# A change to a kernel

A Trainium2 kernel in raw Bass. Each change is traced through the code before it is run; then its result is given, and at the end why.

## The inputs

From the reference program:

~~~python
kernel_name = 'mk_cond_resid_d4_seqx_r2_4a7519'
~~~

The reference program's inputs, by name, type and shape:

~~~text
x: float32 [16, 512, 512]
cond_1024: float32 [16, 512]
itok_BxS_2_50255: int32 [16, 512]
L0_cond_conv_b: float32 [512]
L0_cond_Wp: float32 [512, 128]
L0_cond_bp: float32 [128]
L0_cond_Ws: float32 [512, 64]
L0_cond_bs: float32 [64]
L0_cond_A_log: float32 [64]
L0_cond_dt_log: float32 [64]
L0_cond_Wo: float32 [64, 512]
L0_cond_bo: float32 [512]
L1_cond_Wx: float32 [512, 2048]
L1_cond_Wh: float32 [512, 2048]
L1_cond_b: float32 [2048]
L2_cond_time_maa_k: float32 [512]
L2_cond_time_maa_r: float32 [512]
L2_cond_w_recept: float32 [512, 512]
L2_cond_w_key: float32 [16, 512, 1024]
L2_cond_w_value: float32 [16, 1024, 512]
~~~

## The kernel

This version passes the check below. Parts that the changes do not touch are left out, as marked.

~~~python
from contextlib import ExitStack
import concourse.bass as bass
from concourse import mybir
F32 = mybir.dt.float32
I32 = mybir.dt.int32
F32R = mybir.dt.float32r
ALU = mybir.AluOpType
ACT = mybir.ActivationFunctionType
AX = mybir.AxisListType
P = 128
B, T, D = 16, 512, 512
KD = D // P
H = 512
N_STATE = 64
TAPS = 16
NTOK = B * T
STEPS = 8
TILE = STEPS * B
NTILE = T // STEPS
HALO = (TAPS - 1) * B
WIN = HALO + TILE
# ... lines 22 to 24 left out
CAP = max(4, NTOK // E)
GCOLS = 4 * P
# ... lines 27 to 29 left out
HASH = 5099 % E
class Carver:
    SLAB = 212800
    def __init__(self, nc, ctx):
        self.nc, self.top, self.last, self.made = nc, 0, 0, 0
        self.base = -(-nc.sbuf_base // 32) * 32
        ctx.enter_context(nc.sbuf_tensor("slab", [P, self.SLAB // 4], F32))
    def __call__(self, *shape, dt=F32, at=None):
        size = 4
        for n in shape:
            size *= n
        self.last = self.top if at is None else at
        if at is None:
            self.top += -(-size // 32) * 32
        assert self.top <= self.SLAB, self.top
        self.made += 1
# ... lines 46 to 51 stand in the diff
    y_d = nc.dram_tensor("expert_out_scratch", (E * CAP + 1, D), F32, kind="Internal").ap()
    with ExitStack() as ctx:
        carve = Carver(nc, ctx)
        banks = [ctx.enter_context(nc.psum_tensor(f"bank{i}", [P, 512], F32)) for i in range(8)]
        ident = carve(P)
        cond = carve(KD, B)
        slot = carve(NTILE).bitcast(I32)
        keep = dict(ident=ident, cond=cond, slot=slot)
# ... lines 60 to 66 stand in the diff
        expert_phase(nc, ctx, ins, carve, banks, keep, rows_d, y_d)
        carve.top = base
        mask_phase(nc, ctx, ins, carve, banks, keep, x2_d, r_d, y_d, out)
def route_phase(nc, ctx, ins, carve, banks, keep, slot_d, rows_d, y_d):
    SEG = NTOK // P
    ident, cond, slot = keep["ident"], keep["cond"], keep["slot"]
    zeros = carve(4 * D)
    ids = carve(SEG).bitcast(I32)
    hashed = carve(SEG).bitcast(I32)
    expert = carve(SEG)
    expert_no = carve(E, SEG)
    slot_base = carve(E, SEG)
    onehot = carve(E, SEG)
    segment = carve(E, SEG)
    count = carve(E, SEG)
    before = carve(P)
# ... lines 83 to 85 left out
    psum_off = banks[0]
    def sem(name):
        return ctx.enter_context(nc.semaphore(name))
# ... lines 89 to 93 left out
    with nc.Block() as block:
        @block.sync
        def _(sp):
            sp.dma_start(ids, ins["ids"]).then_inc(ids_landed, 16)
            sp.dma_start(cond, ins["condT"]).then_inc(cond_landed, 16)
# ... lines 99 to 102 left out
            sp.dma_start(y_d[E * CAP:E * CAP + 1, :], zeros[0:1, 0:D]).then_inc(zero_stored, 16)
# ... lines 104 to 106 left out
            src = slot_d.rearrange("(b c t) -> t b c", b=B, t=STEPS)
            for t in range(STEPS):
                sp.dma_start(slot[t * B:(t + 1) * B, :], src[t], allow_slow_non_contiguous=True).then_inc(slots_landed, 16)
            sp.wait_ge(slots_landed, 16 * STEPS)
# ... lines 111 to 113 left out
        def _(pool):
# ... lines 115 to 123 left out
            nc.gpsimd.affine_select(out=ident, in_=ident, compare_op=ALU.not_equal, fill=1.0, base=0,
                                    pattern=[[-1, P]], channel_multiplier=1).then_inc(consts, 1)
            nc.gpsimd.affine_select(out=before, in_=before, compare_op=ALU.is_ge, fill=1.0, base=0,
                                    pattern=[[-1, P]], channel_multiplier=1).then_inc(consts, 1)
# ... lines 128 to 135 left out
        def _(dve):
# ... lines 137 to 140 left out
            v.tensor_scalar(ids, hashed, float(HASH), None, ALU.mult).then_inc(steps, 1)
# ... lines 142 to 148 left out
                            ALU.is_equal).then_inc(steps, 1)
            dve.wait_ge(steps, 5)
            v.tensor_tensor_scan(count.rearrange("p e i -> p (e i)"), segment.rearrange("p e i -> p (e i)"),
                                 onehot.rearrange("p e i -> p (e i)"), 0.0, ALU.mult, ALU.add).then_inc(steps, 1)
            dve.wait_ge(offsets_made, 1)
            v.tensor_copy(offset, psum_off[:, 0:E]).then_inc(steps, 1)
            dve.wait_ge(steps, 7)
            v.tensor_tensor(count, count, offset.unsqueeze(2).broadcast_to([P, E, SEG]),
                            ALU.add).then_inc(steps, 1)
            dve.wait_ge(steps, 8)
            v.scalar_tensor_tensor(out=onehot, in0=count, scalar=float(CAP), in1=onehot, op0=ALU.is_le,
                                   op1=ALU.mult).then_inc(steps, 1)
            v.tensor_tensor(count, count, slot_base, ALU.add).then_inc(steps, 1)
            dve.wait_ge(steps, 10)
            v.tensor_tensor(count, count, onehot, ALU.mult).then_inc(steps, 1)
            dve.wait_ge(steps, 11)
# ... lines 165 to 213 stand in the diff
        with eng.Fori(1, NLOOP) as pair:
            body(2 * pair, pair, 0, 3)
# ... lines 216 to 349 stand in the diff
                a(z_abs, proj_ps[0:N_STATE, 0:TILE], ACT.Abs, bias=bp_b).then_inc(s["soft_abs"], 1)
            def soft_last(n):
                act.wait_ge(s["soft_abs"], n + 1)
# ... lines 353 to 358 stand in the diff
            act.wait_ge(s["small_ready"], 2)
            for i in range(2):
                a(scratch[:, i:i + 1], scratch[:, i:i + 1], ACT.Exp, scale=-1.0).then_inc(s["soft_exp"], 1)
# ... lines 362 to 397 stand in the diff
                        else:
                            dve.wait_ge(s["conv_done"], KD * TAPS * n + KD * (i - 1) + k + 1)
                            v.scalar_tensor_tensor(out=conv[par][:, k, :], in0=src, scalar=taps[:, k, i:i + 1],
                                                   in1=conv[par][:, k, :], op0=ALU.mult,
                                                   op1=ALU.add).then_inc(s["conv_done"], 1)
            def scan(n):
                dve.wait_ge(s["soft_ready"], n + 1)
                v.tensor_tensor(drive_b, z_relu, z_ln, ALU.add).then_inc(s["bt_ready"], 1)
                dve.wait_ge(s["bt_ready"], n + 1)
                dve.wait_ge(s["u_done"], n + 1)
                v.scalar_tensor_tensor(out=drive.rearrange("p b t -> p t b"),
                                       in0=u_ps[0:N_STATE, 0:TILE].rearrange("p (t b) -> p t b", b=B),
                                       scalar=bs, in1=drive_b.rearrange("p (t b) -> p t b", b=B), op0=ALU.add,
                                       op1=ALU.mult).then_inc(s["drive_ready"], 1)
                dve.wait_ge(s["drive_ready"], n + 1)
                v.scalar_tensor_tensor(out=drive[:, :, 0], in0=state[:, :, STEPS - 1], scalar=decay,
                                       in1=drive[:, :, 0], op0=ALU.mult, op1=ALU.add).then_inc(s["carry_added"], 1)
                dve.wait_ge(s["carry_added"], n + 1)
                v.tensor_tensor_scan(state.rearrange("p b t -> p (b t)"), decays.rearrange("p b t -> p (b t)"),
                                     drive.rearrange("p b t -> p (b t)"), 0.0, ALU.mult,
# ... lines 418 to 440 stand in the diff
                                   op1=ALU.add).then_inc(s["small_ready"], 1)
            v.scalar_tensor_tensor(out=scratch[:, 2:3], in0=a_log, scalar=0.0, in1=scratch[:, 1:2], op0=ALU.max,
                                   op1=ALU.add).then_inc(s["small_ready"], 1)
            dve.wait_ge(s["small_ready"], 6)
            v.tensor_tensor(scratch[:, 3:4], delta, scratch[:, 2:3], ALU.mult).then_inc(s["small_ready"], 1)
# ... lines 446 to 485 stand in the diff
            tiles(dve, tile)
def mix_phase(nc, ctx, ins, carve, banks, keep, x2_d, r_d, rows_d):
    ident, cond, slot = keep["ident"], keep["cond"], keep["slot"]
    wr = carve(KD, D)
    maa_k, maa_r = carve(KD), carve(KD)
    win = [carve(KD, B + MIX) for _ in range(2)]
    shift = [carve(KD, MIX) for _ in range(2)]
    xk = [carve(KD, MIX) for _ in range(2)]
    xr = [carve(KD, MIX) for _ in range(2)]
    gate = [carve(KD, MIX) for _ in range(2)]
    rows = [carve(SUB, D) for _ in range(2)]
    index = [[carve(1).bitcast(I32) for _ in range(SUB)] for _ in range(2)]
    r_ps, t_ps = banks[0:4], banks[4:8]
    names = ["weights_landed", "halo_ready", "shift_ready", "xk_ready", "xr_ready", "r_summed", "gate_ready",
             "rows_turned", "rows_ready", "index_ready", "passed"]
    s = {n: ctx.enter_context(nc.semaphore("mx_" + n)) for n in names}
    landed, gate_stored, scattered = ([ctx.enter_context(nc.semaphore(f"mx_{n}{i}")) for i in range(2)]
                                      for n in ("x2_landed", "gate_stored", "scattered"))
    def tiles(eng, body):
        body(0, 0, 0, True)
        body(1, 0, 1, True)
        with eng.Fori(1, NMIX // 2) as pair:
            body(2 * pair, pair, 0, False)
            body(2 * pair + 1, pair, 1, False)
    x2v, rv = x2_d.rearrange("c p n -> p c n"), r_d.rearrange("c p n -> p c n")
    with nc.Block() as block:
        @block.sync
        def _(sp):
            sp.dma_start(wr, ins["wr"]).then_inc(s["weights_landed"], 16)
            sp.dma_start(maa_k, ins["maa_k"]).then_inc(s["weights_landed"], 16)
            sp.dma_start(maa_r, ins["maa_r"]).then_inc(s["weights_landed"], 16)
            def tile(n, pair, par, first):
                if not first:
                    sp.wait_ge(s["xr_ready"], KD * (n - 1))
                if first and par == 0:
                    sp.dma_start(win[0][:, :, B:], x2v[:, :, 0:MIX]).then_inc(landed[0], 16)
                else:
                    sp.dma_start(win[par], x2v[:, :, bass.ds(n * MIX - B, B + MIX)]).then_inc(landed[par], 16)
# ... lines 524 to 527 left out
        def _(pool):
            nc.gpsimd.tensor_copy(win[0][:, :, 0:B], cond).then_inc(s["halo_ready"], 1)
            def tile(n, pair, par, first):
                if not first:
                    pool.wait_ge(scattered[par], 16 * SUB * pair)
                    pool.sem_inc(s["passed"], 1)
# ... lines 534 to 537 left out
                for u in range(SUB):
                    pool.wait_ge(s["rows_ready"], SUB * n + u + 1)
                    pool.sem_inc(s["passed"], 1)
# ... lines 541 to 548 left out
        def _(pe):
            pe.wait_ge(s["weights_landed"], 48)
            def tile(n, pair, par, first):
                for u in range(SUB):
# ... lines 553 to 555 left out
                    for k in range(KD):
                        last = nc.tensor.transpose(t_ps[u][:, k * P:(k + 1) * P], xk[par][:, k, u * P:(u + 1) * P],
                                                   ident)
                    last.then_inc(s["rows_turned"], 1)
                pe.wait_ge(s["xr_ready"], KD * (n + 1))
                for m in range(KD):
                    if not (first and par == 0):
                        pe.wait_ge(s["gate_ready"], KD * n + m - KD + 1)
                    for k in range(KD):
                        last = nc.tensor.matmul(r_ps[m][:, :], wr[:, k, m * P:(m + 1) * P], xr[par][:, k, :],
                                                start=k == 0, stop=k == KD - 1)
                    last.then_inc(s["r_summed"], 1)
            tiles(pe, tile)
        @block.scalar
        def _(act):
            def tile(n, pair, par, first):
                if not first:
                    act.wait_ge(scattered[par], 16 * SUB * pair)
                for u in range(SUB):
                    act.wait_ge(s["rows_turned"], SUB * n + u + 1)
                    nc.scalar.activation(rows[par][:, u, :], t_ps[u][:, :], ACT.Copy).then_inc(s["rows_ready"], 1)
                if not first:
                    act.wait_ge(gate_stored[par], 16 * pair)
# ... lines 579 to 605 left out
def split_products(nc, out, left, right, first, last):
    nc.tensor.matmul(out, left[0], right[0], start=first, stop=False)
    nc.tensor.matmul(out, left[0], right[1], start=False, stop=False)
    return nc.tensor.matmul(out, left[1], right[0], start=False, stop=last)
def expert_phase(nc, ctx, ins, carve, banks, keep, rows_d, y_d):
# ... lines 611 to 636 left out
    def later(e, n):
        return not (isinstance(e, int) and e < n)
    def is_last(e):
        return isinstance(e, int) and e == E - 1
    with nc.Block() as block:
        @block.sync
        def _(sp):
            def load_rows(e, par):
                if later(e, 2):
                    sp.wait_ge(s["turned"], KD * (e - 1))
                src = rows_d[bass.ds(e * CAP, CAP), :].rearrange("(a p) d -> p a d", p=P)
# ... lines 648 to 669 left out
        def _(pe):
            def turn(e, par):
                pe.wait_ge(landed[par], 16 * (e // 2 + 1) if isinstance(e, int) else 8 * (e - par) + 16)
                for k in range(KD):
                    if later(e, 1) or k >= 2:
                        pe.wait_ge(s["xT_ready"], KD * e + k - 1)
                    for a in range(NS):
                        last = nc.tensor.transpose(t_ps[k % 2][:, a * P:(a + 1) * P],
# ... lines 678 to 680 left out
            def one(e, par):
                pe.wait_ge(s["wk_ready"], KD * (e + 1))
                pe.wait_ge(s["xT_ready"], KD * (e + 1))
                for f in range(KF):
                    if later(e, 1) or f >= 4:
                        pe.wait_ge(s["relu_ready"], KF * e + f - 3)
                    cols = slice(f * P, (f + 1) * P)
                    for k in range(KD):
                        last = split_products(nc, h_ps[f % 4][:, :], (wk_hi[:, k, cols], wk_lo[:, k, cols]),
# ... lines 690 to 695 left out
                for a in range(NS):
                    if later(e, 1) or a >= 2:
                        pe.wait_ge(s["y_ready"], NS * e + a - 1)
                    cols = slice(a * P, (a + 1) * P)
                    for f in range(KF):
                        last = split_products(nc, y_ps[a % 2][:, :], (hid_hi[:, f, cols], hid_lo[:, f, cols]),
# ... lines 702 to 770 left out
def mask_phase(nc, ctx, ins, carve, banks, keep, x2_d, r_d, y_d, out):
    ident, cond, slot = keep["ident"], keep["cond"], keep["slot"]
# ... lines 773 to 801 left out
    def units(eng, body):
        for par in range(2):
# ... lines 804 to 807 left out
        for par in range(2):
# ... lines 809 to 814 left out
    with nc.Block() as block:
        @block.sync
        def _(sp):
# ... lines 818 to 823 left out
            def unit(u, par, pair, kind):
# ... lines 825 to 830 left out
        def _(pool):
# ... lines 832 to 837 left out
            def tile(n, quad, i, first):
# ... lines 839 to 843 left out
                pool.sem_inc(s["passed"], 1)
# ... lines 845 to 848 left out
            def unit(u, par, pair, kind):
                pool.wait_ge(s["masked_ready"], u + 1)
                if kind != "first":
                    pool.wait_ge(stored[par], 16 * pair)
# ... lines 853 to 856 left out
        def _(pe):
            def tile(n, quad, i, first):
# ... lines 859 to 861 left out
                for k in range(KD):
                    last = nc.tensor.transpose(t_ps[i % 2][:, k * P:(k + 1) * P], rows[i][:, k * P:(k + 1) * P], ident)
                last.then_inc(s["turned"], 1)
            tiles(pe, tile)
        @block.scalar
        def _(act):
            act.wait_ge(s["places_made"], 4)
            act.wait_ge(s["x3_ready"], NTILE)
# ... lines 870 to 874 left out
            def unit(u, par, pair, kind):
# ... lines 876 to 886 left out
        def _(dve):
            v = nc.vector
            def tile(n, quad, i, first):
                par = i % 2
                dve.wait_ge(s["turned"], n + 1)
                dve.wait_ge(landed[par], 32 * (2 * quad + i // 2 + 1))
                v.tensor_tensor(gated[par].rearrange("p c n -> p (c n)"), t_ps[par][:, :],
                                gate[par].rearrange("p c n -> p (c n)"), ALU.mult).then_inc(s["gated_ready"], 1)
                dve.wait_ge(s["gated_ready"], n + 1)
                for k in range(KD):
                    dst = x3[:, k, :, bass.ds(n * STEPS, STEPS)].rearrange("p b t -> p t b")
                    last = v.tensor_tensor(dst, gated[par][:, k, :].rearrange("p (t b) -> p t b", b=B),
                                           x2[par][:, k, :].rearrange("p (t b) -> p t b", b=B), ALU.add)
                last.then_inc(s["x3_ready"], 1)
            tiles(dve, tile)
            dve.wait_ge(s["x3_ready"], NTILE)
            dve.wait_ge(s["places_made"], 4)
            def invert(u, par):
                c = slice(par, par + 1)
                dve.wait_ge(s["abs_ready"], u + 1)
                v.tensor_scalar(half[:, c], total[:, c], 0.5, None, ALU.mult).then_inc(s["half_ready"], 1)
                dve.wait_ge(s["half_ready"], u + 1)
                v.reciprocal(inv[:, c], half[:, c]).then_inc(s["inv_ready"], 1)
            def unit(u, par, pair, kind):
# ... lines 911 to 914 left out
                v.tensor_scalar(rv[:, c], rcol, -0.001, None, ALU.add).then_inc(s["rv_ready"], 1)
                dve.wait_ge(s["pi_ready"], u + 1)
                v.tensor_tensor_scan(cum, ones, pi[par], 0.0, ALU.mult, ALU.add).then_inc(s["cum_ready"], 1)
                dve.wait_ge(s["rv_ready"], u + 1)
                v.tensor_tensor(limit[:, c], rv[:, c], pi_sum[:, c], ALU.mult).then_inc(s["limit_ready"], 1)
                if not (kind == "last" and par == 1):
                    invert(u + 1, 1 - par)
                dve.wait_ge(s["cum_ready"], u + 1)
                dve.wait_ge(s["limit_ready"], u + 1)
                v.tensor_scalar(flag[:, 0:T], cum, limit[:, c], None, ALU.is_le, ALU.add,
                                accum_out=chosen[:, c]).then_inc(s["chosen_ready"], 1)
                dve.wait_ge(s["chosen_ready"], u + 1)
                v.scalar_tensor_tensor(out=flag, in0=places, scalar=chosen[:, c], in1=ax[par], op0=ALU.is_equal,
                                       op1=ALU.mult, accum_out=level[:, c]).then_inc(s["level_ready"], 1)
                dve.wait_ge(s["level_ready"], u + 1)
                if kind != "first":
                    dve.wait_ge(s["final_ready"], u - 1)
                v.scalar_tensor_tensor(out=masked[par], in0=ax[par][:, 0:T], scalar=level[:, c],
                                       in1=x3_of(u), op0=ALU.is_ge, op1=ALU.mult).then_inc(s["masked_ready"], 1)
            units(dve, unit)
def kernel(**inputs):
    import numpy as _np
    import concourse.bacc as _bacc
    from concourse.bass_utils import run_bass_kernel_spmd as _run
# ... lines 939 to 945 stand in the diff
        "condT": a["cond_1024"].T,
        "Wh": gate_blocks(a["L1_cond_Wh"]), "Wx": gate_blocks(a["L1_cond_Wx"]), "b": gate_blocks(a["L1_cond_b"]),
        "Wp": a["L0_cond_Wp"], "Ws": a["L0_cond_Ws"], "Wo": a["L0_cond_Wo"], "conv_b": a["L0_cond_conv_b"],
        "bo": a["L0_cond_bo"], "bp": a["L0_cond_bp"], "bs": a["L0_cond_bs"], "A_log": a["L0_cond_A_log"],
        "dt_log": a["L0_cond_dt_log"], "wr": a["L2_cond_w_recept"].T, "maa_k": a["L2_cond_time_maa_k"],
        "maa_r": a["L2_cond_time_maa_r"], "wk": a["L2_cond_w_key"].reshape(E * D, FF),
        "wv": a["L2_cond_w_value"].reshape(E * FF, D),
    }
    arrays = {k: _np.ascontiguousarray(v) for k, v in arrays.items()}
    nc = _bacc.Bacc("TRN2", target_bir_lowering=False, num_devices=1)
    ins = {k: nc.dram_tensor("in_" + k, v.shape, mybir.dt.from_np(v.dtype), kind="ExternalInput").ap()
           for k, v in arrays.items()}
# ... lines 958 to 964 stand in the diff
    ins["bp"] = ins["bp"].rearrange("(h p o) -> h p o", h=2, o=1)
    out = nc.dram_tensor("out_0", (P, KD * B * T), F32, kind="ExternalOutput").ap()
    with nc.allow_non_contiguous_dma(reason="a few per-feature parameter columns"):
        build(nc, ins, out)
    r = _run(nc, [{"in_" + k: v for k, v in arrays.items()}], core_ids=[0])
    got = r.results[0]["out_0"].reshape(P, KD, B, T)
    return _np.ascontiguousarray(got.transpose(2, 3, 1, 0)).reshape(B, T, D)
~~~

## The check

Each version is built for the chip and then run in the instruction-level simulator with its race detector on. The run must end, and the outputs must be finite and agree with the reference within bounds. A version can fail by a data race, a semaphore race, a deadlock, NaN or inf, wrong values, a read of memory that it has not written, or a refusal by the build. The simulator fills memory that was never written with NaN and refuses most reads of bytes that still belong to an earlier tile.

## Change 1, to the kernel above

~~~diff
--- before.py
+++ after.py
@@ -46,6 +46,7 @@
         return self.nc.alloc_sbuf_tensor_at(f"buf{self.made}", [P, *shape], dt, offset=self.base + self.last)[:]
 def build(nc, ins, out):
     x2_d = nc.dram_tensor("x2_scratch", (KD, P, NTOK), F32, kind="Internal").ap()
+    xw_d = nc.dram_tensor("input_gates_scratch", (2, KD, TILE, GCOLS), F32, kind="Internal").ap()
     r_d = nc.dram_tensor("gate_scratch", (KD, P, NTOK), F32, kind="Internal").ap()
     slot_d = nc.dram_tensor("slot_scratch", (NTOK,), I32, kind="Internal").ap()
     rows_d = nc.dram_tensor("expert_in_scratch", (E * CAP, D), F32, kind="Internal").ap()
@@ -60,7 +61,7 @@
         base = carve.top
         route_phase(nc, ctx, ins, carve, banks, keep, slot_d, rows_d, y_d)
         carve.top = base
-        recur_phase(nc, ctx, ins, carve, banks, keep, x2_d)
+        recur_phase(nc, ctx, ins, carve, banks, keep, x2_d, xw_d)
         carve.top = base
         mix_phase(nc, ctx, ins, carve, banks, keep, x2_d, r_d, rows_d)
         carve.top = base
@@ -165,49 +166,60 @@
             v.tensor_reduce(slot_f, count.rearrange("p e i -> p i e"), AX.X, ALU.add).then_inc(steps, 1)
             dve.wait_ge(steps, 12)
             v.tensor_scalar(slot_i, slot_f, float(E * CAP), None, ALU.add).then_inc(steps, 1)
-def recur_phase(nc, ctx, ins, carve, banks, keep, x2_d):
+def recur_phase(nc, ctx, ins, carve, banks, keep, x2_d, xw_d):
     ident, cond = keep["ident"], keep["cond"]
+    taps = cond
     wh = carve(KD, 4 * H)
-    wx = carve(KD, 4 * H)
-    xw_bias = carve(4 * H)
-    xw = [carve(4 * H) for _ in range(2)]
-    xin = [carve(KD, WIN) for _ in range(2)]
+    wx_hi = carve(KD, 4 * H, dt=F32R)
+    wx_lo = carve(KD, 4 * H, dt=F32R)
+    wx_raw = carve(KD, 4 * H, at=carve.last)
+    xw_bias = carve(KD, GCOLS)
+    xw = carve(KD, GCOLS)
+    laid = [carve(STEPS, GCOLS) for _ in range(2)]
+    window = [carve(KD, WIN) for _ in range(2)]
+    center = [carve(KD, TILE) for _ in range(2)]
     conv = [carve(KD, TILE) for _ in range(2)]
     x1 = [carve(KD, TILE) for _ in range(2)]
+    x1_hi, x1_lo = ([carve(KD, TILE, dt=F32R) for _ in range(2)] for _ in range(2))
     x2 = [carve(KD, TILE) for _ in range(2)]
     wp = carve(KD, 2 * N_STATE)
     ws = carve(KD, N_STATE)
-    wo = carve(D)[0:N_STATE]
-    taps = cond
-    conv_b, bo = carve(KD), carve(KD)
+    wo = carve(D)[0:N_STATE + 1]
+    conv_b = carve(KD)
     bp_b, bp_c, bs, a_log, dt_log, delta, decay = [carve(1)[0:N_STATE] for _ in range(7)]
     scratch = carve(8)[0:N_STATE]
     decays = carve(B, STEPS)[0:N_STATE]
-    pick = carve(STEPS, 32)
     hT = [carve(KD, 32) for _ in range(2)]
-    sig = carve(3, P)
+    pre_ifg, pre_o = carve(3 * P), carve(P)
+    sig_if, sig_o = carve(2, P), carve(P)
     gcand, cell, term_f, term_i, tcell, hid = [carve(P) for _ in range(6)]
-    c_gate, z_abs, z_exp, z_ln, z_relu, drive_b, y = [carve(TILE)[0:N_STATE] for _ in range(7)]
+    c_gate, z_abs, z_exp, z_ln, z_relu, drive_b = [carve(TILE)[0:N_STATE] for _ in range(6)]
+    y = carve(TILE)[0:N_STATE + 1]
     drive = carve(B, STEPS)[0:N_STATE]
     state = carve(B, STEPS)[0:N_STATE]
-    gates = banks[0:2]
-    turned = banks[2]
+    ifg_ps, o_gate_ps, turned = banks[0], banks[1], banks[2]
     xw_ps = banks[3:5]
-    proj_ps, u_ps, o_ps = banks[5], banks[6], banks[7]
-    names = ["weights_landed", "h0_landed", "bufs_zeroed", "pick_made", "small_ready",
-             "conv_done", "proj_done", "u_done", "gate_c_ready", "soft_exp", "soft_ready", "bt_ready",
-             "drive_ready", "carry_added", "state_ready", "y_ready", "o_done", "x1_ready", "sp_passed",
-             "hT_free", "hT_ready", "hT_turned", "gates_done", "if_ready", "g_ready", "o_ready",
-             "terms_ready", "c_ready", "tc_ready", "h_ready", "xw_summed", "xw_ready", "soft_abs"]
+    proj_ps, u_ps, out_ps = banks[5], banks[6], banks[7]
+    names = ["weights_landed", "wx_landed", "wx_hi_ready", "wx_ready", "bufs_zeroed", "y_ones",
+             "small_ready", "conv_done", "proj_done", "u_done", "gate_c_ready", "soft_exp", "soft_ready",
+             "bt_ready", "drive_ready", "carry_added", "state_ready", "y_ready", "out_done", "x1_ready",
+             "x1_hi_ready", "x1_split", "hT_free", "hT_ready", "hT_turned", "ifg_done", "o_done", "pre_if_ready",
+             "pre_g_ready", "pre_o_ready", "if_ready", "g_ready", "o_ready", "terms_ready", "c_ready",
+             "tc_ready", "h_ready", "xw_summed", "xw_ready", "soft_abs", "sp_passed", "pool_passed"]
     s = {n: ctx.enter_context(nc.semaphore("rc_" + n)) for n in names}
-    x_landed = [ctx.enter_context(nc.semaphore(f"rc_x_landed{i}")) for i in range(2)]
-    x2_stored = [ctx.enter_context(nc.semaphore(f"rc_x2_stored{i}")) for i in range(2)]
+    window_landed, center_landed, laid_landed, x2_stored, xw_stored = (
+        [ctx.enter_context(nc.semaphore(f"rc_{n}{i}")) for i in range(2)]
+        for n in ("window_landed", "center_landed", "laid_landed", "x2_stored", "xw_stored"))
     x_dram = ins["xT"]
     NLOOP = (NTILE - 4) // 2
-    weights = [(wh, ins["Wh"]), (wx, ins["Wx"]), (xw_bias, ins["b"].partition_broadcast(P)),
-               (wp, ins["Wp"]), (ws, ins["Ws"]), (wo, ins["Wo"]), (conv_b, ins["conv_b"]),
-               (bo, ins["bo"]), (bp_b, ins["bp"][0]), (bp_c, ins["bp"][1]), (bs, ins["bs"]),
-               (a_log, ins["A_log"]), (dt_log, ins["dt_log"])]
+    weights = [(taps, ins["condT"]), (conv_b, ins["conv_b"]),
+               (wp, ins["Wp"]), (ws, ins["Ws"]), (wo[0:N_STATE], ins["Wo"]), (wo[N_STATE:], ins["bo"]),
+               (bp_b, ins["bp"][0]), (bp_c, ins["bp"][1]), (bs, ins["bs"]),
+               (a_log, ins["A_log"]), (dt_log, ins["dt_log"]),
+               (xw_bias, ins["b"].partition_broadcast(P).rearrange("p (k n) -> p k n", k=KD)), (wh, ins["Wh"])]
+    PRODUCTS = [2, 2, 3, 3, 3, 3, 0, 0]
+    KEEP_AT = {1: 0, 3: 1, 4: 2, 5: 3}
+    PROJECT_AT, INPUTS_AT, SOFT_AT, SCAN_AT, OUTPUTS_AT = 0, 1, 2, 6, 7
     def tiles(eng, body):
         for n in range(2):
             body(n, 0, n, 3)
@@ -216,134 +228,172 @@
             body(2 * pair + 1, pair, 1, 3)
         for n in range(2 * NLOOP, NTILE):
             body(n, n // 2, n % 2, min(3, NTILE - 1 - n))
+    def later(n, first):
+        return not (isinstance(n, int) and n < first)
     with nc.Block() as block:
         @block.sync
         def _(sp):
-            for dst, src in weights[2:]:
-                sp.dma_start(dst, src).then_inc(s["weights_landed"], 16)
-            sp.wait_ge(s["bufs_zeroed"], 2)
-            sp.dma_start(xin[0][:, :, HALO:], x_dram[:, :, 0:TILE]).then_inc(x_landed[0], 16)
-            sp.dma_start(xin[1][:, :, HALO - TILE:], x_dram[:, :, 0:2 * TILE]).then_inc(x_landed[1], 16)
+            def load_center(m, par):
+                if later(m, 2):
+                    sp.wait_ge(s["x1_ready"], m - 1)
+                    sp.sem_inc(s["sp_passed"], 1)
+                sp.dma_start(center[par], x_dram[:, :, bass.ds(m * TILE, TILE)]).then_inc(center_landed[par], 16)
+            def load_window(m, par):
+                if later(m, 2):
+                    sp.wait_ge(s["conv_done"], KD * TAPS * (m - 1))
+                sp.dma_start(window[par], x_dram[:, :, bass.ds(m * TILE - HALO, WIN)])\
+                    .then_inc(window_landed[par], 16)
+            def lay_out(m, par):
+                def out(q):
+                    sp.wait_ge(s["xw_ready"], KD * m + q + 1)
+                    sp.dma_start(xw_d[par, q], xw[:, q, :]).then_inc(xw_stored[q % 2], 16)
+                def back(q):
+                    sp.wait_ge(xw_stored[q % 2], 32 * m + 16 * (q // 2) + 16)
+                    sp.dma_start(laid[par][32 * q:32 * q + B, :, :],
+                                 xw_d[par, q].rearrange("(t b) n -> b t n", b=B)).then_inc(laid_landed[par], 16)
+                out(0)
+                for q in range(1, KD):
+                    out(q)
+                    back(q - 1)
+                back(KD - 1)
+            sp.wait_ge(s["bufs_zeroed"], 6)
             for dst, src in weights[:2]:
                 sp.dma_start(dst, src).then_inc(s["weights_landed"], 16)
+            sp.dma_start(window[0][:, :, HALO:], x_dram[:, :, 0:TILE]).then_inc(window_landed[0], 16)
+            sp.dma_start(window[1][:, :, HALO - TILE:], x_dram[:, :, 0:2 * TILE]).then_inc(window_landed[1], 16)
+            for dst, src in weights[2:-1]:
+                sp.dma_start(dst, src).then_inc(s["weights_landed"], 16)
+            for m in range(2):
+                load_center(m, m)
+            sp.dma_start(wx_raw, ins["Wx"]).then_inc(s["wx_landed"], 16)
+            sp.dma_start(*weights[-1]).then_inc(s["weights_landed"], 16)
             for m in (2, 3):
-                sp.wait_ge(s["x1_ready"], KD * (m - 1))
-                sp.dma_start(xin[m % 2], x_dram[:, :, m * TILE - HALO:(m + 1) * TILE]).then_inc(x_landed[m % 2], 16)
+                load_window(m, m % 2)
+            lay_out(0, 0)
+            load_center(2, 0)
             def tile(n, pair, par, ahead):
-                if ahead == 3 and not (isinstance(n, int) and n + 4 >= NTILE):
-                    sp.wait_ge(s["x1_ready"], KD * (n + 3))
-                    sp.dma_start(xin[par], x_dram[:, :, bass.ds(n * TILE + 4 * TILE - HALO, WIN)])\
-                        .then_inc(x_landed[par], 16)
+                if ahead == 3:
+                    load_center(n + 3, 1 - par)
+                if ahead >= 1:
+                    lay_out(n + 1, 1 - par)
                 sp.wait_ge(s["hT_free"], STEPS * n + STEPS + 2)
                 sp.sem_inc(s["sp_passed"], 1)
                 sp.dma_start(x2_d.rearrange("c p n -> p c n")[:, :, bass.ds(n * TILE, TILE)], x2[par])\
                     .then_inc(x2_stored[par], 16)
+                if ahead == 3 and not (isinstance(n, int) and n + 4 >= NTILE):
+                    load_window(n + 4, par)
             tiles(sp, tile)
             for par in range(2):
                 sp.wait_ge(x2_stored[par], 16 * NTILE // 2)
         @block.gpsimd
         def _(pool):
             g = nc.gpsimd
-            g.memset(xin[0][:, :, 0:HALO], 0.0).then_inc(s["bufs_zeroed"], 1)
-            g.memset(xin[1][:, :, 0:HALO - TILE], 0.0).then_inc(s["bufs_zeroed"], 1)
+            g.memset(window[0][:, :, 0:HALO], 0.0).then_inc(s["bufs_zeroed"], 1)
+            g.memset(window[1][:, :, 0:HALO - TILE], 0.0).then_inc(s["bufs_zeroed"], 1)
             g.memset(cell, 0.0).then_inc(s["bufs_zeroed"], 1)
             g.memset(state, 0.0).then_inc(s["bufs_zeroed"], 1)
             for par in range(2):
+                g.memset(laid[par], 0.0).then_inc(s["bufs_zeroed"], 1)
+            for par in range(2):
                 g.memset(hT[par], 0.0).then_inc(s["hT_free"], 1)
-            g.memset(decays, 1.0).then_inc(s["pick_made"], 1)
-            g.memset(pick, 0.0).then_inc(s["pick_made"], 1)
+            g.memset(decays, 1.0).then_inc(s["bufs_zeroed"], 1)
             pool.wait_ge(s["hT_free"], 2)
+            pool.wait_ge(s["weights_landed"], 16 * len(weights))
             g.tensor_copy(hT[0][:, :, 0:B], cond).then_inc(s["hT_ready"], 1)
-            pool.wait_ge(s["pick_made"], 2)
-            g.memset(decays[:, :, 0:1], 0.0).then_inc(s["pick_made"], 1)
-            g.affine_select(out=pick[:, :, 0:B], in_=pick[:, :, 0:B], compare_op=ALU.not_equal, fill=1.0,
-                            base=0, pattern=[[-B, STEPS], [-1, B]], channel_multiplier=1)\
-                .then_inc(s["pick_made"], 1)
+            pool.wait_ge(s["bufs_zeroed"], 7)
+            g.memset(decays[:, :, 0:1], 0.0).then_inc(s["bufs_zeroed"], 1)
+            def split_low(n, par):
+                pool.wait_ge(s["x1_hi_ready"], n + 1)
+                if later(n, 2):
+                    pool.wait_ge(s["xw_summed"], KD * n - KD)
+                g.tensor_tensor(x1_lo[par], x1[par], x1_hi[par].bitcast(F32), ALU.subtract)\
+                    .then_inc(s["x1_split"], 1)
+            for n in range(2):
+                split_low(n, n)
             def tile(n, pair, par, ahead):
-                pool.wait_ge(s["x1_ready"], KD * (n + 1))
-                if not (isinstance(n, int) and n < 2):
+                if later(n, 2):
                     pool.wait_ge(x2_stored[par], 16 * pair)
                 for st in range(STEPS):
                     pool.wait_ge(s["hT_ready"], STEPS * n + st + 2)
                     cols = slice(st * B, (st + 1) * B)
                     g.tensor_tensor(x2[par][:, :, cols], x1[par][:, :, cols], hT[(st + 1) % 2][:, :, 0:B], ALU.add)\
                         .then_inc(s["hT_free"], 1)
+                if ahead >= 2:
+                    split_low(n + 2, par)
             tiles(pool, tile)
         @block.tensor
         def _(pe):
             mm = nc.tensor.matmul
             def project(n, par):
                 pe.wait_ge(s["conv_done"], KD * TAPS * (n + 1))
-                if not (isinstance(n, int) and n == 0):
+                if later(n, 1):
                     pe.wait_ge(s["soft_abs"], n)
                 for k in range(KD):
                     last = mm(proj_ps[:, 0:TILE], wp[:, k, :], conv[par][:, k, :], start=k == 0, stop=k == KD - 1)
                 last.then_inc(s["proj_done"], 1)
             def inputs(n, par):
-                if not (isinstance(n, int) and n == 0):
+                pe.wait_ge(center_landed[par], 16 * (n // 2 + 1) if isinstance(n, int) else 8 * (n - par) + 16)
+                if later(n, 1):
                     pe.wait_ge(s["drive_ready"], n)
                 for k in range(KD):
-                    last = mm(u_ps[0:N_STATE, 0:TILE], ws[:, k, :], xin[par][:, k, HALO:], start=k == 0,
+                    last = mm(u_ps[0:N_STATE, 0:TILE], ws[:, k, :], center[par][:, k, :], start=k == 0,
                               stop=k == KD - 1)
                 last.then_inc(s["u_done"], 1)
             def outputs(n, par):
                 pe.wait_ge(s["y_ready"], n + 1)
                 for m in range(KD):
-                    last = mm(o_ps[:, m * P:(m + 1) * P], wo[:, m * P:(m + 1) * P], y, start=True, stop=True)
-                last.then_inc(s["o_done"], 1)
-            def input_gates(n, par, q, ks):
-                if ks[0] == 0:
-                    pe.wait_ge(s["x1_ready"], KD * (n + 1))
-                    if not (isinstance(n, int) and n == 0 and q < 2):
+                    last = mm(out_ps[:, m * P:(m + 1) * P], wo[:, m * P:(m + 1) * P], y, start=True, stop=True)
+                last.then_inc(s["out_done"], 1)
+            def input_products(n, par, units):
+                for unit in units:
+                    q, k = unit // KD, unit % KD
+                    if unit == 0:
+                        pe.wait_ge(s["x1_split"], n + 1)
+                    if k == 0 and (later(n, 1) or q >= 2):
                         pe.wait_ge(s["xw_ready"], KD * n + q - 1)
-                for k in ks:
-                    last = mm(xw_ps[q % 2][:, :], x1[par][:, k, :], wx[:, k, q * GCOLS:(q + 1) * GCOLS],
-                              start=k == 0, stop=k == KD - 1)
-                if ks[-1] == KD - 1:
-                    last.then_inc(s["xw_summed"], 1)
-            def pick_inputs(n, par, st):
-                pe.wait_ge(s["xw_ready"], KD * (n + 1))
-                for j in range(KD):
-                    mm(gates[st % 2][32 * j:32 * j + 32, :], pick[:, st, :], xw[par][:, j * GCOLS:(j + 1) * GCOLS],
-                       start=True, stop=False, skip_group_check=True)
+                    last = split_products(nc, xw_ps[q % 2][:, :], (x1_hi[par][:, k, :], x1_lo[par][:, k, :]),
+                                          (wx_hi[:, k, q * GCOLS:(q + 1) * GCOLS],
+                                           wx_lo[:, k, q * GCOLS:(q + 1) * GCOLS]), k == 0, k == KD - 1)
+                    if k == KD - 1:
+                        last.then_inc(s["xw_summed"], 1)
             pe.wait_ge(s["weights_landed"], 16 * len(weights))
+            pe.wait_ge(s["bufs_zeroed"], 8)
+            pe.wait_ge(s["y_ones"], 1)
             for n in range(2):
                 project(n, n)
                 inputs(n, n)
                 outputs(n, n)
-            for q in range(KD):
-                input_gates(0, 0, q, range(KD))
-            pe.wait_ge(s["pick_made"], 4)
-            pick_inputs(0, 0, 0)
+            pe.wait_ge(s["wx_ready"], KD)
+            input_products(0, 0, range(KD * KD))
             def tile(n, pair, par, ahead):
+                done = 0
                 for st in range(STEPS):
                     pe.wait_ge(s["hT_ready"], STEPS * n + st + 1)
-                    for k in range(KD):
-                        for j in range(KD):
-                            last = mm(gates[st % 2][32 * j:32 * j + 32, :], hT[st % 2][:, k, :],
-                                      wh[:, k, j * GCOLS:(j + 1) * GCOLS], start=False, stop=k == KD - 1,
-                                      skip_group_check=True)
-                    last.then_inc(s["gates_done"], 1)
+                    for bank, c0, c1, done_sem in ((ifg_ps, 0, 3 * P, "ifg_done"), (o_gate_ps, 3 * P, 4 * P, "o_done")):
+                        for k in range(KD):
+                            for j in range(KD):
+                                last = mm(bank[32 * j:32 * j + 32, 0:c1 - c0], hT[st % 2][:, k, :],
+                                          wh[:, k, j * GCOLS + c0:j * GCOLS + c1], start=k == 0, stop=k == KD - 1,
+                                          skip_group_check=True)
+                        last.then_inc(s[done_sem], 1)
                     if ahead >= 1:
-                        input_gates(n + 1, 1 - par, st // 2, (0, 1) if st % 2 == 0 else (2, 3))
-                    if ahead >= 2 and st == 0:
+                        input_products(n + 1, 1 - par, range(done, done + PRODUCTS[st]))
+                        done += PRODUCTS[st]
+                    if ahead >= 2 and st == PROJECT_AT:
                         project(n + 2, par)
+                    if ahead >= 2 and st == INPUTS_AT:
                         inputs(n + 2, par)
-                    if ahead >= 2 and st == 6:
+                    if ahead >= 2 and st == OUTPUTS_AT:
                         outputs(n + 2, par)
                     pe.wait_ge(s["h_ready"], STEPS * n + st + 1)
                     nc.tensor.transpose(turned[:, 0:P], hid, ident).then_inc(s["hT_turned"], 1)
-                    if st < STEPS - 1:
-                        pick_inputs(n, par, st + 1)
-                    elif ahead >= 1:
-                        pick_inputs(n + 1, 1 - par, 0)
             tiles(pe, tile)
         @block.scalar
         def _(act):
             a = nc.scalar.activation
             def soft_first(n):
                 act.wait_ge(s["proj_done"], n + 1)
-                if not (isinstance(n, int) and n == 0):
+                if later(n, 1):
                     act.wait_ge(s["y_ready"], n)
                 a(c_gate, proj_ps[N_STATE:2 * N_STATE, 0:TILE], ACT.Tanh, bias=bp_c).then_inc(s["gate_c_ready"], 1)
                 a(z_relu, proj_ps[0:N_STATE, 0:TILE], ACT.Relu, bias=bp_b)
@@ -353,6 +403,11 @@
                 a(z_exp, z_abs, ACT.Exp, scale=-1.0).then_inc(s["soft_exp"], 1)
                 act.wait_ge(s["soft_exp"], n + 3)
                 a(z_ln, z_exp, ACT.Ln, bias=1.0).then_inc(s["soft_ready"], 1)
+            def split_high(n, par):
+                act.wait_ge(s["x1_ready"], n + 1)
+                if later(n, 2):
+                    act.wait_ge(s["xw_summed"], KD * n - KD)
+                a(x1_hi[par], x1[par], ACT.Copy).then_inc(s["x1_hi_ready"], 1)
             act.wait_ge(s["weights_landed"], 16 * len(weights))
             for i, src in enumerate((dt_log, a_log)):
                 a(scratch[:, i:i + 1], src, ACT.Abs).then_inc(s["small_ready"], 1)
@@ -362,36 +417,43 @@
             act.wait_ge(s["soft_exp"], 2)
             for i in range(2):
                 a(scratch[:, i:i + 1], scratch[:, i:i + 1], ACT.Ln, bias=1.0).then_inc(s["small_ready"], 1)
+            act.wait_ge(s["wx_landed"], 16)
+            for k in range(KD):
+                a(wx_hi[:, k, :], wx_raw[:, k, :], ACT.Copy).then_inc(s["wx_hi_ready"], 1)
             for n in range(2):
                 soft_first(n)
                 soft_last(n)
+                split_high(n, n)
             def tile(n, pair, par, ahead):
                 for st in range(STEPS):
                     t1 = STEPS * n + st + 1
-                    bank = gates[st % 2]
-                    act.wait_ge(s["gates_done"], t1)
-                    a(sig[:, 0:2, :].rearrange("p a b -> p (a b)"), bank[:, 0:2 * P], ACT.Sigmoid)\
+                    act.wait_ge(s["pre_if_ready"], t1)
+                    a(sig_if, pre_ifg[:, 0:2 * P].rearrange("p (a b) -> p a b", a=2), ACT.Sigmoid)\
                         .then_inc(s["if_ready"], 1)
-                    a(gcand, bank[:, 3 * P:4 * P], ACT.Tanh).then_inc(s["g_ready"], 1)
-                    a(sig[:, 2, :], bank[:, 2 * P:3 * P], ACT.Sigmoid).then_inc(s["o_ready"], 1)
+                    act.wait_ge(s["pre_g_ready"], t1)
+                    a(gcand, pre_ifg[:, 2 * P:], ACT.Tanh).then_inc(s["g_ready"], 1)
+                    act.wait_ge(s["pre_o_ready"], t1)
+                    a(sig_o, pre_o, ACT.Sigmoid).then_inc(s["o_ready"], 1)
                     act.wait_ge(s["c_ready"], t1)
                     a(tcell, cell, ACT.Tanh).then_inc(s["tc_ready"], 1)
-                    if ahead >= 2 and st == 1:
+                    if ahead >= 2 and st == SOFT_AT:
                         soft_first(n + 2)
-                    if ahead >= 2 and st == 2:
+                    if ahead >= 2 and st == SOFT_AT + 1:
                         soft_last(n + 2)
+                    if ahead >= 2 and st == STEPS - 1:
+                        split_high(n + 2, par)
             tiles(act, tile)
         @block.vector
         def _(dve):
             v = nc.vector
             def convolve(n, pair, par, lots):
                 if 0 in lots:
-                    dve.wait_ge(x_landed[par], 16 * (pair + 1))
-                    if not (isinstance(n, int) and n < 2):
+                    dve.wait_ge(window_landed[par], 16 * (pair + 1))
+                    if later(n, 2):
                         dve.wait_ge(s["proj_done"], n - 1)
                 for i in lots:
                     for k in range(KD):
-                        src = xin[par][:, k, i * B:i * B + TILE]
+                        src = window[par][:, k, i * B:i * B + TILE]
                         if i == 0:
                             v.tensor_scalar(conv[par][:, k, :], src, taps[:, k, 0:1], conv_b[:, k:k + 1], ALU.mult,
                                             ALU.add).then_inc(s["conv_done"], 1)
@@ -418,23 +480,20 @@
                                      ALU.add).then_inc(s["state_ready"], 1)
                 dve.wait_ge(s["state_ready"], n + 1)
                 dve.wait_ge(s["gate_c_ready"], n + 1)
-                v.scalar_tensor_tensor(out=y.rearrange("p (t b) -> p t b", b=B),
+                v.scalar_tensor_tensor(out=y[0:N_STATE].rearrange("p (t b) -> p t b", b=B),
                                        in0=state.rearrange("p b t -> p t b"), scalar=delta,
                                        in1=c_gate.rearrange("p (t b) -> p t b", b=B), op0=ALU.mult,
                                        op1=ALU.mult).then_inc(s["y_ready"], 1)
             def add_block(n, par):
-                dve.wait_ge(s["o_done"], n + 1)
-                if not (isinstance(n, int) and n < 2):
+                dve.wait_ge(s["out_done"], n + 1)
+                if later(n, 2):
                     dve.wait_ge(s["hT_free"], STEPS * n - STEPS + 2)
-                for m in range(KD):
-                    v.scalar_tensor_tensor(out=x1[par][:, m, :], in0=o_ps[:, m * P:(m + 1) * P],
-                                           scalar=bo[:, m:m + 1], in1=xin[par][:, m, HALO:], op0=ALU.add,
-                                           op1=ALU.add).then_inc(s["x1_ready"], 1)
-            def keep_inputs(n, par, q):
+                v.tensor_tensor(x1[par].rearrange("p k n -> p (k n)"), out_ps[:, :],
+                                center[par].rearrange("p k n -> p (k n)"), ALU.add).then_inc(s["x1_ready"], 1)
+            def keep_inputs(n, q):
                 dve.wait_ge(s["xw_summed"], KD * n + q + 1)
-                cols = slice(q * GCOLS, (q + 1) * GCOLS)
-                v.tensor_tensor(xw[par][:, cols], xw_ps[q % 2][:, :], xw_bias[:, cols],
-                                ALU.add).then_inc(s["xw_ready"], 1)
+                v.tensor_tensor(xw[:, q, :], xw_ps[q % 2][:, :], xw_bias[:, q, :], ALU.add)\
+                    .then_inc(s["xw_ready"], 1)
             dve.wait_ge(s["weights_landed"], 16 * len(weights))
             dve.wait_ge(s["small_ready"], 4)
             v.scalar_tensor_tensor(out=delta, in0=dt_log, scalar=0.0, in1=scratch[:, 0:1], op0=ALU.max,
@@ -446,40 +505,54 @@
             dve.wait_ge(s["small_ready"], 7)
             v.tensor_scalar(decay, scratch[:, 3:4], -1.0, 1.0, ALU.mult, ALU.add).then_inc(s["small_ready"], 1)
             dve.wait_ge(s["small_ready"], 8)
-            dve.wait_ge(s["pick_made"], 3)
+            nc.vector.memset(y[N_STATE:], 1.0).then_inc(s["y_ones"], 1)
+            dve.wait_ge(s["bufs_zeroed"], 8)
             flat = decays.rearrange("p b t -> p (b t)")
             v.tensor_scalar(flat, flat, decay, None, ALU.mult).then_inc(s["small_ready"], 1)
             dve.wait_ge(s["small_ready"], 9)
-            dve.wait_ge(s["bufs_zeroed"], 4)
             convolve(0, 0, 0, range(TAPS))
+            for k in range(KD):
+                dve.wait_ge(s["wx_hi_ready"], k + 1)
+                v.tensor_tensor(wx_lo[:, k, :], wx_raw[:, k, :], wx_hi[:, k, :].bitcast(F32), ALU.subtract)\
+                    .then_inc(s["wx_ready"], 1)
+            scan(0)
+            add_block(0, 0)
             convolve(1, 0, 1, range(TAPS))
-            for n in range(2):
-                scan(n)
-                add_block(n, n)
+            scan(1)
+            add_block(1, 1)
             for q in range(KD):
-                keep_inputs(0, 0, q)
+                keep_inputs(0, q)
             convolve(2, 1, 0, range(TAPS))
             def tile(n, pair, par, ahead):
+                dve.wait_ge(laid_landed[par], 16 * KD * (pair + 1))
                 for st in range(STEPS):
                     t1 = STEPS * n + st + 1
+                    dve.wait_ge(s["ifg_done"], t1)
+                    v.tensor_tensor(pre_ifg[:, 0:2 * P], ifg_ps[:, 0:2 * P], laid[par][:, st, 0:2 * P], ALU.add)\
+                        .then_inc(s["pre_if_ready"], 1)
+                    v.tensor_tensor(pre_ifg[:, 2 * P:], ifg_ps[:, 2 * P:3 * P], laid[par][:, st, 2 * P:3 * P],
+                                    ALU.add).then_inc(s["pre_g_ready"], 1)
                     dve.wait_ge(s["if_ready"], t1)
-                    v.tensor_tensor(term_f, sig[:, 1, :], cell, ALU.mult).then_inc(s["terms_ready"], 1)
+                    v.tensor_tensor(term_f, sig_if[:, 1, :], cell, ALU.mult).then_inc(s["terms_ready"], 1)
+                    dve.wait_ge(s["o_done"], t1)
+                    v.tensor_tensor(pre_o, o_gate_ps[:, 0:P], laid[par][:, st, 3 * P:], ALU.add)\
+                        .then_inc(s["pre_o_ready"], 1)
                     dve.wait_ge(s["g_ready"], t1)
-                    v.tensor_tensor(term_i, sig[:, 0, :], gcand, ALU.mult).then_inc(s["terms_ready"], 1)
+                    v.tensor_tensor(term_i, sig_if[:, 0, :], gcand, ALU.mult).then_inc(s["terms_ready"], 1)
                     dve.wait_ge(s["terms_ready"], 2 * t1)
                     v.tensor_tensor(cell, term_f, term_i, ALU.add).then_inc(s["c_ready"], 1)
                     dve.wait_ge(s["o_ready"], t1)
                     dve.wait_ge(s["tc_ready"], t1)
-                    v.tensor_tensor(hid, sig[:, 2, :], tcell, ALU.mult).then_inc(s["h_ready"], 1)
+                    v.tensor_tensor(hid, sig_o, tcell, ALU.mult).then_inc(s["h_ready"], 1)
                     dve.wait_ge(s["hT_turned"], t1)
                     dve.wait_ge(s["hT_free"], t1)
                     v.tensor_copy(hT[(st + 1) % 2].rearrange("p k b -> p (k b)"), turned[:, 0:P])\
                         .then_inc(s["hT_ready"], 1)
-                    if ahead >= 1 and st % 2 == 1:
-                        keep_inputs(n + 1, 1 - par, st // 2)
-                    if ahead >= 2 and st == 3:
+                    if ahead >= 1 and st in KEEP_AT:
+                        keep_inputs(n + 1, KEEP_AT[st])
+                    if ahead >= 2 and st == SCAN_AT:
                         scan(n + 2)
-                    if ahead >= 2 and st == 7:
+                    if ahead >= 2 and st == STEPS - 1:
                         add_block(n + 2, par)
                     if ahead >= 3:
                         convolve(n + 3, pair + 1 + par, 1 - par, (2 * st, 2 * st + 1))
@@ -939,7 +1012,8 @@
     a = {k: _np.asarray(v) for k, v in inputs.items()}
     def gate_blocks(w):
         lead = w.shape[:-1]
-        return _np.swapaxes(w.reshape(lead + (4, KD, P)), -3, -2).reshape(lead + (4 * H,))
+        by_gate = w.reshape(lead + (4, KD, P))[..., (0, 1, 3, 2), :, :]
+        return _np.swapaxes(by_gate, -3, -2).reshape(lead + (4 * H,))
     arrays = {
         "xT": a["x"].transpose(2, 1, 0).reshape(KD, P, NTOK),
         "ids": a["itok_BxS_2_50255"].reshape(P, NTOK // P),
@@ -958,7 +1032,8 @@
     ins["xT"] = ins["xT"].rearrange("c p n -> p c n")
     for k in ("condT", "Wh", "Wx", "Wp", "Ws", "wr", "wk", "wv"):
         ins[k] = ins[k].rearrange("(k p) n -> p k n", p=P)
-    for k in ("conv_b", "bo", "maa_k", "maa_r"):
+    ins["bo"] = ins["bo"].rearrange("(o n) -> o n", o=1)
+    for k in ("conv_b", "maa_k", "maa_r"):
         ins[k] = ins[k].rearrange("(k p) -> p k", p=P)
     for k in ("bs", "A_log", "dt_log"):
         ins[k] = ins[k].rearrange("(p o) -> p o", o=1)
~~~

### Trace

1. The diff, hunk by hunk.
- `build`: adds the DRAM scratch `xw_d` (2, KD, TILE, GCOLS) and passes it on.
- Recur buffers: `wx` becomes `wx_hi`/`wx_lo` (F32R), with `wx_raw` at `carve.last`. `xin` becomes `window` and `center`. `xw` becomes single and `laid` is double. `x1_hi`/`x1_lo` are added, `pick` and the on-chip `bo` column go, and `wo` and `y` grow to 65 partitions.
- Banks and semaphores: bank 0 holds i, f, g; bank 1 holds o; new semaphores are named.
- SP: `load_center`, `load_window`, `lay_out`. Pool: `split_low`. PE: split products. ACT: `split_high` and reads of `pre_*`. DVE: the `pre_*` adds, `KEEP_AT`, and a one-instruction `add_block`.
- Host: gate order (0,1,3,2), and `bo` as a row.

2. Space, in bytes per partition. Kept: 512+256+256 = 1024. Three weight slabs: 98304. `xw_bias` and `xw`: 16384. `laid`: 32768. `window`: 2·5888 = 11776. `center`, `conv`, `x1`, `x1_hi`, `x1_lo`, `x2`: 6·4096 = 24576. `wp`, `ws`, `wo`: 5120. Small columns, `scratch`, `decays`: 32+224+32+512 = 800. `hT`: 1024. Gate buffers: 2048+1536+3072 = 6656. The last nine tiles: 4608. The sum is 203040, below 212800.

3. Does `wx_raw` over `wx_lo` corrupt anything? The generator order puts `wx_lo` last, so `carve.last` is its offset and the sizes agree. ACT writes `wx_hi[:, k, :]` after `wx_landed` 16; DVE subtracts after `wx_hi_ready` k+1 and writes exactly the bytes it reads. The Trainium skill (VectorE page) gives `tensor_tensor` no two-port mode, so the half-split in-place hazard does not arise. PE waits for `wx_ready` KD. Closed.

4. Start-up semaphores. Pool raises `bufs_zeroed` for two windows, `cell`, `state` and two `laid`, which is 6; `decays` makes 7 and its column 8. SP waits for 6, Pool itself for 7, DVE and PE for 8. `cond` is reloaded from the same `condT`, and Pool now waits for all of `weights_landed` before copying it. SP issues every weight before its first wait on computed data. Counts agree.

5. Can start-up deadlock? DVE runs convolve(0), the `wx_lo` split, scan(0), add_block(0), convolve(1), scan(1). ACT splits `wx_hi`, then runs soft(0), then `split_high(0,0)`, which waits for `x1_ready` 1. PE runs project(0), inputs(0), outputs(0). add_block(0) needs outputs(0), which needs scan(0), which needs soft(0); none needs `split_high`. soft(1) needs project(1), which needs convolve(1), placed after add_block(0). `load_window(2)` waits for 64 and `load_window(3)` for 128 on `conv_done`; both come before `lay_out(0)`. No cycle.

6. `center`. `load_center(m)` waits for `x1_ready` m-1, hence add_block(m-2), which waited for `out_done`; on PE inputs(m-2) precedes outputs(m-2), and scan also waited for `u_done`. Both readers are finished. For m=2 the wait is 1; tile 10 loads 13 after 12; tile 60 loads 63. `inputs` waits for `8*(n - par) + 16`: m=12 gives 112 = 16·7, seven loads. Matches. `window` is now read only by `convolve`, and its reload waits for `conv_done` KD·TAPS·(m-1).

7. The trip through DRAM. `out(q)` increments `xw_stored[q % 2]` and `back(q)` waits for `32 * m + 16 * (q // 2) + 16`. Could q=0 and q=2 be in flight together and fill one wait, as the skill's DMA page warns? The order is out0, out1, back0, out2, back1, out3, back2, back3. back0 has waited for store 0 before out2 is issued, and back1 has waited for store 1 before out3. For m=5 the waits are 176, 176, 192, 192. Unambiguous.

8. Is single `xw` overwritten while still being stored? `keep_inputs(n+1, q)` runs inside DVE tile n, which began with `laid_landed[par]` at 64·(pair+1). Those reads back were issued after SP saw each store finish. That wait also proves the read of `xw_d[par]` over before tile n+2 rewrites it. `laid[1-par]` is rewritten only after `xw_ready` of tile n+1, raised by DVE after its tile n-1 reads. Pad rows 32q+16 onwards hold the memset zeros. Closed.

9. Products by hand. The sum 2+2+3+3+3+3 is 16. q0 ends at st 1, q1 (unit 7) at st 3, q2 (unit 11) at st 4, q3 (unit 15) at st 5, which are exactly the keys of `KEEP_AT`. Unit 8 at st 3 needs q0 kept, done at st 1. Unit 12 at st 4 needs q1 kept, done at the end of DVE st 3, whose only new need is unit 7 from PE st 3. No cycle, and each bank of `xw_ps` is read before reuse.

10. `x1` and its halves. At tile n, DVE's `add_block(n+2)` waits for `hT_free` 8n+10, meaning all Pool reads of tile n (2 memsets plus 8(n+1)). ACT's earlier read of `x1` reaches Pool through `x1_hi_ready`. The dropped Pool wait on `x1_ready` is replaced by that same chain. Both splits wait for `xw_summed` KD·(m-1), covering the products of m-2. PE's wait on `x1_split` covers both halves. Does Pool's `split_low` at tile end hold up PE? It needs only outputs at st 7 and `add_block`, both before tile n+1's products.

11. Gate banks. With single banks, does step t+1 overwrite unread sums? PE waits for `hT_ready` t+1, incremented by DVE after its reads of `ifg_ps` and `o_gate_ps`. Each j has its own quadrant and `start=k == 0` clears only that bank and quadrant, as the skill's PSUM page states. One input per DVE add is in PSUM. `pre_*` are rewritten after `if_ready`, `g_ready`, `o_ready`; `cell` feeds the next `term_f` after `tc_ready`, a true wait.

12. Values. The old code took sigmoid on blocks 0, 1, 2 and tanh on block 3; the permutation puts g third and o last, as the new slices read, and it covers Wh, Wx and b alike. Row 64 of `wo` is `bo` and row 64 of `y` is 1.0, with `y_ones` awaited by PE; scan writes only rows 0 to 63. `xw` rows are t·B+b, and `"(t b) n -> b t n"` places batch on partitions 32q+b.

13. Scan timing. scan(n+2) at DVE st 6 has u from PE st 1 and soft from ACT st 2 and 3; outputs at PE st 7 follow y. `out_ps` is read by add_block before the next scan. In the tail, n=61, 62, 63 have ahead 2, 1, 0, and loads, products and keeps share those guards.

14. Legality. F32R pairs go through `split_products`, already used by the expert phase; its casts are among lines left out, so Pool writing an F32R tile is the residual doubt. Pool touches no PSUM operand.

15. No fault was found. The riskiest access is the rewrite of single `xw`, closed by `dve.wait_ge(laid_landed[par], 16 * KD * (pair + 1))`. The forecast is that the version passes.

Verdict before the run: it passes the check (chance of passing: 80 in 100).

### Result

The version passed the check.

## Why change 1 passed

A near version failed with a data race:

~~~text
RaceCondition: Serialization hazard (Pool instruction with Q7 core 4 writing SBUF partitions 64-79 then Pool instruction with Q7 core 0 writing SBUF partitions 64-79): the earlier instruction is Pool instruction #22 and engine Pool is only synchronized with Pool instructions through #14 when the current instruction issues; two Q7 cores both reading, or both writing, the same 16 SBUF partitions at the same time can corrupt data and hang the Pool engine (seen on trn2 hardware). Make the Pool engine wait for the earlier instruction's completion before it issues the current one.
Earlier instruction:
[cut]
~~~

From that version to this one:

~~~diff
--- before.py
+++ after.py
@@ -201,5 +201,5 @@
     xw_ps = banks[3:5]
     proj_ps, u_ps, out_ps = banks[5], banks[6], banks[7]
-    names = ["weights_landed", "wx_landed", "wx_hi_ready", "wx_ready", "bufs_zeroed", "h0_zeroed",
+    names = ["weights_landed", "wx_landed", "wx_hi_ready", "wx_ready", "bufs_zeroed", "y_ones",
              "small_ready", "conv_done", "proj_done", "u_done", "gate_c_ready", "soft_exp", "soft_ready",
              "bt_ready", "drive_ready", "carry_added", "state_ready", "y_ready", "out_done", "x1_ready",
@@ -298,8 +298,8 @@
                 g.memset(hT[par], 0.0).then_inc(s["hT_free"], 1)
             g.memset(decays, 1.0).then_inc(s["bufs_zeroed"], 1)
-            g.memset(y[N_STATE:], 1.0).then_inc(s["bufs_zeroed"], 1)
             pool.wait_ge(s["hT_free"], 2)
+            pool.wait_ge(s["weights_landed"], 16 * len(weights))
             g.tensor_copy(hT[0][:, :, 0:B], cond).then_inc(s["hT_ready"], 1)
-            pool.wait_ge(s["bufs_zeroed"], 8)
+            pool.wait_ge(s["bufs_zeroed"], 7)
             g.memset(decays[:, :, 0:1], 0.0).then_inc(s["bufs_zeroed"], 1)
             def split_low(n, par):
@@ -358,5 +358,6 @@
                         last.then_inc(s["xw_summed"], 1)
             pe.wait_ge(s["weights_landed"], 16 * len(weights))
-            pe.wait_ge(s["bufs_zeroed"], 9)
+            pe.wait_ge(s["bufs_zeroed"], 8)
+            pe.wait_ge(s["y_ones"], 1)
             for n in range(2):
                 project(n, n)
@@ -505,5 +506,6 @@
             v.tensor_scalar(decay, scratch[:, 3:4], -1.0, 1.0, ALU.mult, ALU.add).then_inc(s["small_ready"], 1)
             dve.wait_ge(s["small_ready"], 8)
-            dve.wait_ge(s["bufs_zeroed"], 9)
+            nc.vector.memset(y[N_STATE:], 1.0).then_inc(s["y_ones"], 1)
+            dve.wait_ge(s["bufs_zeroed"], 8)
             flat = decays.rearrange("p b t -> p (b t)")
             v.tensor_scalar(flat, flat, decay, None, ALU.mult).then_inc(s["small_ready"], 1)
~~~

The change adds row 64 of `y` as a constant 1.0, so something must write partition 64. The near version did it on Pool: `g.memset(y[N_STATE:], 1.0)`. The rule comes from the message: two Q7 cores both writing the same 16 partitions need a wait for the earlier instruction's completion. Cores are counted from the operand's start partition, so this memset puts core 0 on partition 64, while a full-height memset from partition 0 puts core 4 on 64-79. The message reports this: core 4, then core 0, Pool synchronized only through #14 while the earlier is #22. The full-height partner is likely `g.memset(hT[par], 0.0)` for par 1, since `decays` spans only 64 partitions; the message does not name the pair.

The passing version writes the row with `nc.vector.memset(y[N_STATE:], 1.0).then_inc(s["y_ones"], 1)` and PE waits `pe.wait_ge(s["y_ones"], 1)`. The printed Pool compute operands of this phase then all start at partition 0, so each core keeps its own partitions. The `bufs_zeroed` waits on PE and DVE fall from 9 to 8, and Pool's own from 8 to 7.

The same diff adds `pool.wait_ge(s["weights_landed"], 16 * len(weights))`, which orders the copy of `cond` after the DMA that rewrites it through `taps`; the fault without it alone is not run.

The trace in hindsight. The forecast was right. The closest steps are 4, which counted `bufs_zeroed` and noted the `cond` wait, and 12, which noted `y_ones`; but no step asked which Q7 cores write which partitions, the risk the near version met. Step 3's "The generator order puts `wx_lo` last" is false: `wx_hi` and `wx_lo` are two plain assignments; the offset conclusion stands. Step 10's "it needs only outputs at st 7 and `add_block`" is false: `split_low` waits for `x1_hi_ready`, so ACT's `split_high` too, and for `xw_summed`. The space sum recounts to 203040. Step 14 leaned on left-out lines for F32R; the pass settles that the build and simulator accept Pool writing `x1_lo`, and settles nothing on a chip.

To carry over. When a change adds a Pool write whose operand starts at a partition other than 0, count the Q7 cores from that start and check for a completion wait after any earlier Pool write of the same 16 partitions by another core.
